# A change to a kernel

A Trainium2 kernel in raw Bass for eight cores. Each change is traced through the code before it is run; then its result is given, and at the end why.

## The inputs

From the reference program:

~~~python
kernel_name = 'mk_sandwich_d1_jaxref_2048_f7ac39'
def setup_inputs(seed: int = 0):
    np.random.seed(seed)
    _w = jnp.asarray
    def _L0_attn_setup():
        import jax, jax.numpy as jnp
        import numpy as np
        D_MODEL = 2048
        NUM_HEADS = 16
        DILATION = 2
        SEG = 512
        HEAD_DIM = D_MODEL // NUM_HEADS
        def _dilated_attention(x):
            B, N, D = x.shape
            w, r, H, hd = (SEG, DILATION, NUM_HEADS, HEAD_DIM)
            pad = -N % w
            x = jnp.pad(x, ((0, 0), (0, pad), (0, 0)))
            Np = N + pad
            nseg = Np // w
            s = w // r
            xs = x.reshape(B, nseg, w, H, hd).transpose(0, 1, 3, 2, 4)
            offsets = jnp.arange(H) % r
            idx = offsets[:, None] + jnp.arange(s)[None, :] * r
            g = jnp.take_along_axis(xs, idx[None, None, :, :, None], axis=3)
            scale = jnp.asarray(hd, x.dtype) ** (-0.5)
            scores = jnp.einsum('bnhqd,bnhkd->bnhqk', g, g) * scale
            attn = jax.nn.softmax(scores, axis=-1)
            out = jnp.einsum('bnhqk,bnhkd->bnhqd', attn, g)
            out_full = jnp.zeros((B, nseg, H, w, hd), dtype=x.dtype)
            out_full = out_full.at[:, :, jnp.arange(H)[:, None], idx, :].set(out)
            out_full = out_full.transpose(0, 1, 3, 2, 4).reshape(B, Np, D)
            return out_full[:, :N, :]
        key = jax.random.key(seed)
        x = jax.random.normal(key, (4, 8192, D_MODEL), dtype=jnp.float32)
        return {'x': x}
    _L0_attn_in = _L0_attn_setup()
    def _L0_ffn_setup():
        import jax, jax.numpy as jnp
        import numpy as np
        TOP_K = 2
        key = jax.random.key(seed)
        ks = jax.random.split(key, 6)
        B, S, H, F, E = (1, 2048, 2048, 1408, 8)
        Fs = 2 * F
        std = jnp.float32(0.02)
        return {'hidden_states': jax.random.normal(ks[0], (B, S, H), jnp.float32), 'gate_weight': jax.random.normal(ks[1], (E, H), jnp.float32) * std, 'gate_up_weights': jax.random.normal(ks[2], (E, 2 * F, H), jnp.float32) * std, 'down_weights': jax.random.normal(ks[3], (E, H, F), jnp.float32) * std, 'shared_gate_up': jax.random.normal(ks[4], (2 * Fs, H), jnp.float32) * std, 'shared_down': jax.random.normal(ks[5], (H, Fs), jnp.float32) * std}
    _L0_ffn_in = _L0_ffn_setup()
    _d = {
        "L0_attn_x": _L0_attn_in["x"],
        "L0_ffn_gate_weight": _L0_ffn_in["gate_weight"],
        "L0_ffn_gate_up_weights": _L0_ffn_in["gate_up_weights"],
        "L0_ffn_down_weights": _L0_ffn_in["down_weights"],
        "L0_ffn_shared_gate_up": _L0_ffn_in["shared_gate_up"],
        "L0_ffn_shared_down": _L0_ffn_in["shared_down"],
    }
    _x0 = _d["L0_attn_x"]
    _d["L0_attn_x"] = jax.random.normal(jax.random.fold_in(jax.random.key(seed), 1), (16, 2048, 2048), dtype=_x0.dtype)
    del _x0
    return _d
~~~

## The kernel

This version passes the check below. Parts that the changes do not touch are left out, as marked.

~~~python
import numpy as np
import ml_dtypes
from contextlib import ExitStack
import concourse.bass as bass
import concourse.mybir as mybir
from concourse.bass_utils import run_bass_kernel_spmd
F32 = mybir.dt.float32
BF16 = mybir.dt.bfloat16
F16 = mybir.dt.float16
I32 = mybir.dt.int32
AF = mybir.ActivationFunctionType
ALU = mybir.AluOpType
AX = mybir.AxisListType
D = 2048
T = 4096
TB = 256
NG = T // TB
HC = 16
NHG = 8
F = 1408
NF = 11
NE = 8
NR = 2 * T // TB + NE - 1
NB = 2 * NG + NR
R0 = NG
S0 = NG + NR
EPS = 1e-5
SCL = 128.0 ** -0.5
OOB = float(1 << 20)
VP = 130
C_W8, C_KB, C_JB, C_PC = 0, 16, 32, 72
C_N = C_PC + NF
def build_program():
    nc = bass.Bass("TRN2", target_bir_lowering=False)
    x_in = nc.dram_tensor("x", [T, D], F32, kind="ExternalInput").ap()
    wgu_in = nc.dram_tensor("wgu_in", [NE * NF * 128, 4096], F32, kind="ExternalInput").ap()
    wdn_in = nc.dram_tensor("wdn_in", [NE * 4 * 128, NF * 512], F32, kind="ExternalInput").ap()
    sgu_in = nc.dram_tensor("sgu_in", [2 * NF * 128, 4096], F32, kind="ExternalInput").ap()
    sdn_in = nc.dram_tensor("sdn_in", [2 * 4 * 128, NF * 512], F32, kind="ExternalInput").ap()
    gate_in = nc.dram_tensor("gate_in", [128, HC * NE], F32, kind="ExternalInput").ap()
    cmat_in = nc.dram_tensor("cmat_in", [128, 384], BF16, kind="ExternalInput").ap()
    cst_in = nc.dram_tensor("cst_in", [128, C_N], F32, kind="ExternalInput").ap()
    tok_in = nc.dram_tensor("tok_in", [128, T // 128], F32, kind="ExternalInput").ap()
    iota_in = nc.dram_tensor("iota_in", [128, 256], BF16, kind="ExternalInput").ap()
    out = nc.dram_tensor("out", [T, D], F32, kind="ExternalOutput").ap()
    x1_d = nc.dram_tensor("x1_d", [T, D], BF16, kind="Internal").ap()
    xn2_d = nc.dram_tensor("xn2_d", [T, D], BF16, kind="Internal").ap()
    xt_d = nc.dram_tensor("xt_d", [NG * 128, HC * TB], BF16, kind="Internal").ap()
    ysh_d = nc.dram_tensor("ysh_d", [T, D], F32, kind="Internal").ap()
    wdn_d = nc.dram_tensor("wdn_d", [NE * 4 * 128, NF * 512], BF16, kind="Internal").ap()
    sgu_d = nc.dram_tensor("sgu_d", [NF * 128, 4096], BF16, kind="Internal").ap()
    sdn_d = nc.dram_tensor("sdn_d", [4 * 128, NF * 512], BF16, kind="Internal").ap()
    yr_d = nc.dram_tensor("yr_d", [NR * TB, D], F32, kind="Internal").ap()
    base = (nc.sbuf_base + 63) // 64 * 64
    place = [base]
    def sb(name, cols, dt, at=None):
        size = cols * (2 if dt in (BF16, F16) else 4)
        if at is None:
            at = place[0]
            place[0] = at + (size + 31) // 32 * 32
        return nc.alloc_sbuf_tensor_at(name, [128, cols], dt, offset=at), at
    wgu = [sb(f"wgu{i}", 4096, BF16)[0] for i in range(NF)]
    wdn = [sb(f"wdn{i}", NF * 512, BF16)[0] for i in range(4)]
    xT, _ = sb("xT", HC * TB, BF16)
    act, _ = sb("act", NF * TB, BF16)
    sil = [sb(f"sil{i}", TB, F32)[0] for i in range(2)]
    sga, sga_at = sb("sga", TB, F32)
    xn, slot0 = sb("xn", 2 * NHG * VP, BF16)
    xnT, xnT_at = sb("xnT", NHG * TB, BF16)
    xb, xb_at = [], []
    for i in range(2):
        a, at = sb(f"xb{i}", 2 * D, BF16)
        xb.append(a)
        xb_at.append(at)
    pex, pts = [], []
    for i in range(2):
# ... lines 77 to 83 left out
    for i in range(3):
        a, at = sb(f"ys{i}", 1024, F32)
        ys.append(a)
        if i == 0:
            slot1 = at
    xr, yat = [], []
    for i in range(2):
        a, at = sb(f"xr{i}", 2 * D, BF16)
        xr.append(a)
        yat.append(sb(f"yat{i}", D, F32, at)[0])
    fy, fr1, fr2, fx1 = [], [], [], []
    for i, at in enumerate((slot0, slot1)):
        fy.append(sb(f"fy{i}", D, F32, at)[0])
        fr1.append(sb(f"fra{i}", D, F32, at + 8192)[0])
        fx1.append(sb(f"fx{i}", D, BF16, at + 16384)[0])
        fr2.append(sb(f"frb{i}", D, F32, at + 20480)[0])
    wix, _ = sb("wix", NR * 15, I32, tab_at)
    tix, _ = sb("tix", NR * 2, I32, tab_at + 2368)
    tmpa, _ = sb("tmpa", NR * NE, F32, xb_at[0])
    tmpb, _ = sb("tmpb", NR * NE, F32, xb_at[0] + 1280)
    tmpc, _ = sb("tmpc", 64 * NE, F32, xb_at[0] + 2560)
    tmpd, _ = sb("tmpd", 80, F32, xb_at[0] + 4608)
    tmpe, _ = sb("tmpe", 80, F32, xb_at[0] + 7040)
    tbe, _ = sb("tbe", 12 * 40, F32, xb_at[0] + 5120)
    ohl = [sb(f"ohl{i}", 4 * 128, F16, xnT_at + 1024 * i)[0] for i in range(4)]
    ohh = [sb(f"ohh{i}", 4 * 256, F16, xb_at[1] + 2048 * i)[0] for i in range(4)]
    iot, _ = sb("iot", 256, BF16, slot0)
    lst, _ = sb("lst", 256, F16, slot0 + 512)
    sel, _ = sb("sel", 2 * 2 * NR, F16, slot0 + 1024)
    qix, _ = sb("qix", 64, I32, slot0 + 1344)
    lo, _ = sb("lo", 64, F32, slot0 + 1600)
    hi, _ = sb("hi", 64, F32, slot0 + 1856)
    cmat, _ = sb("cmat", 384, BF16)
    gts, _ = sb("gts", HC * NE, BF16)
    cst, _ = sb("cst", C_N, F32)
    tok, _ = sb("tok", T // 128, F32)
    st1, _ = sb("st1", 48, F32)
    st2, _ = sb("st2", 24, F32)
    ln1, _ = sb("ln1", 8, F32)
    ln2, _ = sb("ln2", 16, F32)
    ln3, _ = sb("ln3", 8, F32)
    nmx, _ = sb("nmx", 16, F32)
    lg, _ = sb("lg", 16, F32)
    ex, _ = sb("ex", 16, F32)
    ra, _ = sb("ra", 16, F32)
    rb, _ = sb("rb", 16, F32)
    rc, _ = sb("rc", 16, F32)
    m1, _ = sb("m1", 16, F32)
    m2, _ = sb("m2", 16, F32)
    msk, _ = sb("msk", 16, BF16)
    rsm, _ = sb("rsm", 16, F32)
    cnt, _ = sb("cnt", 8, F32)
    eid, _ = sb("eid", 64, F32)
    rnk, _ = sb("rnk", 64, F32)
    cmb, _ = sb("cmb", 64, F32)
    rpo, _ = sb("rpo", 64, I32, sga_at)
    assert place[0] <= nc.sbuf_usable_end, (place[0], nc.sbuf_usable_end)
    def apx(t, off, dims):
        return bass.AP(t, off, [[t.shape[1], 128]] + [list(d) for d in dims])
    def drm(t, off, dims):
        return bass.AP(t.tensor, off, [list(d) for d in dims])
    IDN = cmat[:, 0:128]
    UPP = cmat[:, 128:256]
    ONE = cmat[:, 256:384]
    with ExitStack() as ctx:
        En = ctx.enter_context
        ps = [En(nc.psum_tensor(f"ps{i}", [128, 512], F32)) for i in range(8)]
        pst = [p[:, :].bitcast(BF16).tensor for p in ps]
        GU = [0, 1]
        SB = [2, 3, 4]
        TPB = 5
        DN = [6, 7]
        def xbk(j):
            return [5, 2, 3, 4] if j < NG - 1 else [5, 4, 3, 4]
        def sem(n):
            return En(nc.semaphore(n))
        p_nt, p_sc, p_pt, p_av = sem("p_nt"), sem("p_sc"), sem("p_pt"), sem("p_av")
        p_gu, p_dn, p_xt, p_gate, p_rank = (sem("p_gu"), sem("p_dn"), sem("p_xt"),
                                            sem("p_gate"), sem("p_rank"))
        p_oh, p_tix = sem("p_oh"), sem("p_tix")
# ... lines 164 to 170 left out
        v_msk, v_rk, v_plc, v_wix, v_rpo = (sem("v_msk"), sem("v_rk"), sem("v_plc"),
                                            sem("v_wix"), sem("v_rpo"))
        v_oh, v_lst, v_tix = sem("v_oh"), sem("v_lst"), sem("v_tix")
        v_ya, v_ln4, v_out = sem("v_ya"), sem("v_ln4"), sem("v_out")
        d_cst, d_gts = sem("d_cst"), sem("d_gts")
        d_x = [sem(f"d_x{i}") for i in range(2)]
        d_w = [sem(f"d_w{i}") for i in range(15)]
        d_iot = sem("d_iot")
        d_xr = [sem(f"d_xr{i}") for i in range(2)]
        d_fra = [sem(f"d_fra{i}") for i in range(2)]
        d_frb = [sem(f"d_frb{i}") for i in range(2)]
        d_x1 = [sem(f"d_x1s{i}") for i in range(2)]
        d_xn2 = [sem(f"d_xn2s{i}") for i in range(2)]
        d_xts = sem("d_xts")
        d_wdb, d_shb = sem("d_wdb"), sem("d_shb")
        d_ys = [sem(f"d_ys{i}") for i in range(3)]
        d_fl = [sem(f"d_fl{i}") for i in range(2)]
        d_xtl, d_xtt = sem("d_xtl"), sem("d_xtt")
        d_out = [sem(f"d_out{i}") for i in range(2)]
        GU4 = [2, 3, 1, 0]
        DN4 = [4, 5, 6, 7]
        def gu_bank(n):
            return ps[GU[n % 2] if n < NF * S0 else GU4[(n - NF * S0) % 4]]
        def dn_bank(n):
            return ps[DN[n % 2] if n < 8 * S0 else DN4[(n - 8 * S0) % 4]]
        def w_loads(B):
            return 1 if B < R0 else (B - R0 + 2 if B < S0 else NR + 2)
        block = En(nc.Block(no_gpsimd_drain=True))
        @block.tensor
        def _(t):
            def attn_transposes(g, tt):
                t.wait_ge(v_xn, g + 1)
                bank = (TPB, SB[0])[tt]
                if g > 0:
                    t.wait_ge(a_xt, 4 * (g - 2) + 1 + tt if g >= 2 else 0)
                for h in range(NHG):
                    i = t.transpose(apx(pst[bank], h * 128, [[1, 128]]),
                                    apx(xn, tt * NHG * VP + h * VP, [[1, 128]]), IDN)
                i.then_inc(p_nt, 1)
# ... lines 210 to 223 left out
            def prob_transposes(k, h):
                t.wait_ge(a_exp, 8 * k + h + 1)
                if h >= 1:
                    t.wait_ge(a_pt, 8 * k + h)
                for kc in range(2):
                    for qc in range(2):
                        i = t.transpose(apx(pst[TPB], kc * 256 + qc * 128, [[1, 128]]),
                                        pex[h % 2][:, qc * 256 + kc * 128: qc * 256 + kc * 128 + 128],
                                        IDN)
                i.then_inc(p_pt, 1)
            def attn_out(k, h):
                t.wait_ge(a_pt, 8 * k + h + 1)
                if h < 2:
                    t.wait_ge(a_dn, max(0, 8 * (k - 2)))
                else:
                    t.wait_ge(v_av, 8 * k + h - 1)
                bank = ps[DN[h % 2]]
# ... lines 241 to 247 left out
            def gate_up(B, i):
                n = NF * B + i
                t.wait_ge(d_w[i], 16 * w_loads(B))
                if n < NF * S0:
                    t.wait_ge(v_act, max(0, n - 1))
                elif n >= NF * S0 + 2:
                    t.wait_ge(v_act, n - 3)
                if i == 0:
                    if B < R0:
                        t.wait_ge(a_xt, 4 * (B + 1))
                    elif B < S0:
                        t.wait_ge(d_xtt, 32 * (B - R0 + 1))
                    else:
                        t.wait_ge(d_xtl, 16 * (B - S0 + 1))
                bank = gu_bank(n)
                for part in range(2):
                    for hc in range(HC):
                        m = t.matmul(bank[:, part * 256:(part + 1) * 256],
                                     wgu[i][:, hc * 256 + part * 128: hc * 256 + part * 128 + 128],
                                     xT[:, hc * 256:(hc + 1) * 256],
                                     start=(hc == 0), stop=(hc == HC - 1))
                m.then_inc(p_gu, 1)
            def down(B, i):
                n = 8 * B + i
                tt, h4 = divmod(i, 4)
                t.wait_ge(d_w[NF + h4], 16 * w_loads(B))
                if 2 <= n < 8 * S0:
                    t.wait_ge(a_dn, n - 1)
                elif 8 * S0 + 2 <= n < 8 * S0 + 4:
                    t.wait_ge(a_dn, n - 3)
                elif n >= 8 * S0 + 4:
                    t.wait_ge(v_ya, n - 3 - 8 * S0)
                if B + 2 < NG and i < 2:
                    t.wait_ge(v_av, 8 * (B + 2) + 7 + i)
                if i == 0:
                    t.wait_ge(v_act, NF * B + NF - 1)
                bank = dn_bank(n)
                for fc in range(NF):
                    if i == 0 and fc == NF - 1:
                        t.wait_ge(v_act, NF * B + NF)
                    m = t.matmul(bank[:, :],
                                 act[:, fc * 256 + tt * 128: fc * 256 + tt * 128 + 128],
                                 wdn[h4][:, fc * 512:(fc + 1) * 512],
                                 start=(fc == 0), stop=(fc == NF - 1))
                m.then_inc(p_dn, 1)
            def block_transposes(j, b):
# ... lines 294 to 306 left out
                for h in range(8):
                    i = t.transpose(apx(pst[bank], h * 128, [[1, 128]]),
                                    xr[j % 2][:, tt * D + half * 1024 + h * 128:
                                              tt * D + half * 1024 + h * 128 + 128], IDN)
                i.then_inc(p_xt, 1)
            def gate(g):
                t.wait_ge(a_xt, 4 * (g + 1))
                for tt in range(2):
                    for hc in range(HC):
                        i = t.matmul(ps[SB[1]][:, tt * 8: tt * 8 + 8],
                                     xT[:, hc * 256 + tt * 128: hc * 256 + tt * 128 + 128],
                                     gts[:, hc * 8:(hc + 1) * 8],
                                     start=(hc == 0), stop=(hc == HC - 1))
                i.then_inc(p_gate, 1)
            def ranks(g):
                t.wait_ge(v_msk, g + 1)
                t.wait_ge(a_xt, 4 * (g + 1))
                bank = ps[SB[2]]
                t.matmul(bank[:, 0:8], UPP, msk[:, 0:8], start=True, stop=True)
                t.matmul(bank[:, 8:16], UPP, msk[:, 8:16], start=True, stop=False)
                t.matmul(bank[:, 8:16], ONE, msk[:, 0:8], start=False, stop=True)
                t.matmul(bank[:, 16:24], ONE, msk[:, 0:8], start=True, stop=False)
                i = t.matmul(bank[:, 16:24], ONE, msk[:, 8:16], start=False, stop=True)
                i.then_inc(p_rank, 1)
# ... lines 331 to 344 left out
            def tokens_of_blocks():
                t.wait_ge(v_lst, 2)
                for h in range(2):
                    i = t.matmul(ps[SB[0]][:, 256: 256 + 2 * NR], lst[:, h * 128:(h + 1) * 128],
                                 sel[:, h * 2 * NR:(h + 1) * 2 * NR], start=(h == 0), stop=(h == 1))
                i.then_inc(p_tix, 1)
# ... lines 351 to 354 left out
            for k in range(NB + 2):
                B = k - 2
# ... lines 357 to 385 left out
        def _(s):
            def silu_part(B, i):
                n = NF * B + i
                s.wait_ge(p_gu, n + 1)
                s.wait_ge(v_act, max(0, n - 1))
                src = gu_bank(n)[:, 0:256]
                if B < R0:
                    s.activation(sil[n % 2][:, :], src, AF.Tanh, scale=0.5).then_inc(a_sil, 1)
                else:
                    s.activation(sil[n % 2][:, :], src, AF.Silu).then_inc(a_sil, 1)
            def attn_evict(g, tt):
                bank = (TPB, SB[0])[tt]
                s.wait_ge(p_nt, 2 * g + tt + 1)
                s.activation(apx(xnT, tt * 128, [[256, 8], [1, 128]]),
                             apx(pst[bank], 0, [[128, 8], [1, 128]]), AF.Copy).then_inc(a_nt, 1)
            def prob_evict(k, h):
                s.wait_ge(p_pt, 8 * k + h + 1)
                s.wait_ge(p_av, max(0, 8 * k + h - 1))
                s.activation(pts[h % 2][:, :], apx(pst[TPB], 0, [[1, 512]]),
                             AF.Copy).then_inc(a_pt, 1)
            def exps(k, h):
                s.wait_ge(v_nm, 8 * k + h + 1)
                s.wait_ge(p_pt, max(0, 8 * k + h - 1))
                o = 4 * (h % 3)
                for qc in range(2):
                    i = s.activation(pex[h % 2][:, qc * 256:(qc + 1) * 256],
                                     ps[SB[h % 3]][:, qc * 256:(qc + 1) * 256], AF.Exp,
                                     bias=nmx[:, o + 2 + qc: o + 3 + qc], scale=SCL)
                i.then_inc(a_exp, 1)
            def down_evict(B, i):
                n = 8 * B + i
                q = n // 2
                s.wait_ge(p_dn, n + 1)
                s.wait_ge(d_ys[q % 3], 16 * (q // 3))
                s.activation(ys[q % 3][:, (i % 2) * 512: (i % 2) * 512 + 512],
                             ps[DN[n % 2]][:, :], AF.Copy).then_inc(a_dn, 1)
            def block_evict(j, b):
                tt, half = divmod(b, 2)
                s.wait_ge(p_xt, 4 * j + b + 1)
                if b == 0 and j >= 1:
                    s.wait_ge(d_xts, 16 * min(j, NG))
                    s.wait_ge(p_gate, min(j, NG))
                s.activation(apx(xT, half * 8 * 256 + tt * 128, [[256, 8], [1, 128]]),
                             apx(pst[xbk(j)[b]], 0, [[128, 8], [1, 128]]), AF.Copy).then_inc(a_xt, 1)
            def attn_norm(k):
                s.wait_ge(v_ln2, k + 1)
                for tt in range(2):
                    a = yat[k % 2][:, tt * 1024:(tt + 1) * 1024]
                    s.activation(a, a, AF.Identity, bias=ln2[:, 14 + tt: 15 + tt],
                                 scale=ln2[:, 12 + tt: 13 + tt]).then_inc(a_yn, 1)
            def route_exp(g):
                s.wait_ge(v_rd, g + 1)
                s.wait_ge(v_plc, g)
                s.activation(ex[:, :], ra[:, :], AF.Exp).then_inc(a_rex, 1)
            def residual(g, tt):
                n = 2 * g + tt
                s.wait_ge(v_ln4, n + 1)
                s.activation(fr1[tt][:, :], fx1[tt][:, :], AF.Identity,
                             bias=ln3[:, 6 + tt: 7 + tt]).then_inc(a_res, 1)
            attn_evict(0, 0)
            attn_evict(0, 1)
            for k in range(NB + 2):
                B = k - 2
                for i in range(NF):
                    if B >= 0 and i >= 1:
                        silu_part(B, i - 1)
                    if k < NG and 2 <= i < 10:
                        prob_evict(k, i - 2)
                    if k < NG and i < 8:
                        exps(k, i)
                    if 2 <= k < NG + 2 and i == (6 if k < NG + 1 else 1):
                        route_exp(k - 2)
                    if B >= S0 + 1 and i == 1:
                        residual(B - 1 - S0, 1)
                for i in range(8):
# ... lines 461 to 468 left out
                    if i >= 1 and 0 <= B < S0:
                        down_evict(B, i - 1)
                    if i == (4 if B >= 0 else 7) and k < NG:
                        attn_norm(k)
                if 0 <= B < S0:
# ... lines 474 to 476 left out
        def _(v):
            own = [0]
            def mark(i):
                i.then_inc(v_own, 1)
                own[0] += 1
            def settle():
                v.wait_ge(v_own, own[0])
# ... lines 484 to 497 left out
            def row_max(k, h):
                o = 4 * (h % 3)
                v.wait_ge(p_sc, 8 * k + h + 1)
                mark(v.tensor_reduce(nmx[:, o: o + 2],
                                     apx(ps[SB[h % 3]], 0, [[256, 2], [1, 256]]),
                                     axis=AX.X, op=ALU.max, negate=True))
                settle()
                v.tensor_scalar(nmx[:, o + 2: o + 4], nmx[:, o: o + 2], SCL, None,
                                op0=ALU.mult).then_inc(v_nm, 1)
# ... lines 507 to 521 left out
            def attn_evict(k, h):
                bank = ps[DN[h % 2]]
                v.wait_ge(p_av, 8 * k + h + 1)
                if h == 0 and k >= 2:
                    v.wait_ge(d_xn2[k % 2], 32 * (k // 2))
                    v.wait_ge(p_xt, 4 * (k - 1))
                mark(v.reciprocal(nmx[:, 12 + 2 * (h % 2): 14 + 2 * (h % 2)],
                                  apx(bank, 128, [[129, 2]])))
                settle()
                v.tensor_tensor(apx(yat[k % 2], h * 128, [[1024, 2], [1, 128]]),
                                apx(bank, 0, [[129, 2], [1, 128]]),
                                apx(nmx, 12 + 2 * (h % 2), [[1, 2], [0, 128]]),
                                op=ALU.mult).then_inc(v_av, 1)
            def ln1_stats(g, c):
                if c == 0:
                    v.wait_ge(d_x[g % 2], 32 * (g // 2 + 1))
                mark(v.bn_stats(st1[:, c * 6:(c + 1) * 6], xb[g % 2][:, c * 512:(c + 1) * 512]))
# ... lines 539 to 603 left out
            def two(buf):
                return apx(buf, 0, [[8, 2], [1, 8]])
            def per_tile(buf, o):
                return apx(buf, o, [[1, 2], [0, 8]])
            def logits(g):
                v.wait_ge(p_gate, g + 1)
                v.wait_ge(v_plc, g)
                v.tensor_copy(lg[:, :], ps[SB[1]][:, 0:16]).then_inc(v_lg, 1)
# ... lines 612 to 678 left out
            def split_ranks(g, n):
                def cols(buf):
                    return apx(buf, 2 * g, [[32, 2], [1, 2 * n]])
                v.wait_ge(v_plc, g + n)
                mark(v.tensor_scalar(cols(qix), cols(rnk), 1.0 / 128, -63.5 / 128,
                                     op0=ALU.mult, op1=ALU.add))
                settle()
                mark(v.scalar_tensor_tensor(cols(lo), cols(qix), -128.0, cols(rnk),
                                            op0=ALU.mult, op1=ALU.add))
                mark(v.scalar_tensor_tensor(cols(hi), cols(eid), 32.0, cols(qix),
                                            op0=ALU.mult, op1=ALU.add))
                settle()
            def one_hots(g):
                if g >= 4:
                    v.wait_ge(p_oh, g - 3)
                for u in range(4):
                    n = 32 * (u // 2) + 2 * g + u % 2
                    mark(v.tensor_scalar(ohl[g % 4][:, u * 128:(u + 1) * 128], iot[:, 0:128],
                                         lo[:, n: n + 1], tok[:, 2 * g + u % 2: 2 * g + u % 2 + 1],
                                         op0=ALU.is_equal, op1=ALU.mult))
                    i = v.tensor_scalar(ohh[g % 4][:, u * 256:(u + 1) * 256], iot[:, :],
                                        hi[:, n: n + 1], None, op0=ALU.is_equal)
                    if u < 3:
                        mark(i)
                settle()
                i.then_inc(v_oh, 1)
            def tb(n, w=NR):
                return tbe[:, n * 40: n * 40 + w]
            def blk(n):
                return apx(tbe, n * 40, [[1, NR], [0, NE]])
            def exv(n):
                return apx(tbe, n * 40, [[0, NR], [1, NE]])
            A3 = apx(tmpa, 0, [[NE, NR], [1, NE]])
            B3 = apx(tmpb, 0, [[NE, NR], [1, NE]])
            def blocks_table1():
# ... lines 714 to 721 left out
                for step in range(1, NE):
                    src = 0 if step == 1 else 1
                    mark(v.tensor_tensor(tbe[:, 40 + step: 41 + step], tbe[:, step: step + 1],
                                         tbe[:, src * 40 + step - 1: src * 40 + step], op=ALU.add))
                    settle()
                mark(v.tensor_copy(tbe[:, 40:41], tbe[:, 0:1]))
                settle()
                mark(v.tensor_tensor(tb(2, 8), tb(1, 8), tb(0, 8), op=ALU.subtract))
            def blocks_table2():
                mark(v.tensor_tensor(A3, apx(cst, C_JB, [[1, NR], [0, NE]]), exv(1), op=ALU.is_ge))
                settle()
                mark(v.tensor_reduce(tb(3), A3, axis=AX.X, op=ALU.add))
                settle()
                mark(v.memset(tbe[:, 4 * 40: 4 * 40 + 1], 0.0))
                mark(v.tensor_tensor(tbe[:, 4 * 40 + 1: 4 * 40 + NR], tbe[:, 3 * 40 + 1: 3 * 40 + NR],
                                     tbe[:, 3 * 40: 3 * 40 + NR - 1], op=ALU.is_equal))
                mark(v.tensor_tensor(A3, blk(3), apx(cst, C_JB, [[0, NR], [1, NE]]),
                                     op=ALU.is_equal))
                settle()
                mark(v.scalar_tensor_tensor(tb(5), tb(3), float(NE), tb(4),
                                            op0=ALU.is_ge, op1=ALU.max))
                mark(v.tensor_tensor(B3, A3, exv(2), op=ALU.mult))
                settle()
                mark(v.tensor_scalar(tb(5), tb(5), OOB, None, op0=ALU.mult))
                mark(v.tensor_reduce(tb(6), B3, axis=AX.X, op=ALU.add))
                settle()
# ... lines 748 to 752 left out
                mark(v.tensor_tensor(apx(wix, 0, [[15, NR], [1, NF]]),
                                     apx(tbe, 7 * 40, [[1, NR], [0, NF]]),
                                     apx(cst, C_PC, [[0, NR], [1, NF]]), op=ALU.add))
                i = v.tensor_tensor(apx(wix, NF, [[15, NR], [1, 4]]),
                                    apx(tbe, 8 * 40, [[1, NR], [0, 4]]),
                                    apx(cst, C_PC, [[0, NR], [1, 4]]), op=ALU.add)
                settle()
                i.then_inc(v_wix, 1)
            def blocks_table3():
# ... lines 762 to 764 left out
                mark(v.tensor_reduce(tb(10), B3, axis=AX.X, op=ALU.add))
                mark(v.tensor_scalar(tb(9), tb(9), float(TB), None, op0=ALU.mult))
                settle()
                mark(v.tensor_tensor(tb(10), tb(10), tb(9), op=ALU.subtract))
# ... lines 769 to 779 left out
                for h in range(2):
                    i = v.tensor_scalar(sel[:, h * 2 * NR:(h + 1) * 2 * NR], tmpd[:, 0: 2 * NR],
                                        cst[:, C_PC + h: C_PC + h + 1], None, op0=ALU.is_equal)
                    if h == 0:
                        mark(i)
                settle()
                i.then_inc(v_lst, 1)
            def lists_out():
                v.wait_ge(p_oh, NG)
                v.tensor_copy(lst[:, :], ps[SB[0]][:, 0:256]).then_inc(v_lst, 1)
            def tokens_out():
                v.wait_ge(p_tix, 1)
                v.scalar_tensor_tensor(tix[:, :], ps[SB[0]][:, 256: 256 + 2 * NR], float(T // 2),
                                       tmpe[:, 0: 2 * NR], op0=ALU.add,
                                       op1=ALU.add).then_inc(v_tix, 1)
            def rows_of_tokens():
                C3 = apx(tmpc, 0, [[NE, 64], [1, NE]])
                mark(v.tensor_tensor(C3, apx(eid, 0, [[1, 64], [0, NE]]),
                                     apx(cst, C_JB, [[0, 64], [1, NE]]), op=ALU.is_equal))
                settle()
                mark(v.tensor_tensor(C3, C3, apx(tbe, 2 * 40, [[0, 64], [1, NE]]), op=ALU.mult))
                settle()
                mark(v.tensor_reduce(tmpd[:, 0:64], C3, axis=AX.X, op=ALU.add))
                settle()
                v.scalar_tensor_tensor(rpo[:, :], tmpd[:, 0:64], float(TB), rnk[:, :],
                                       op0=ALU.mult, op1=ALU.add).then_inc(v_rpo, 1)
            def routed_sum(g, tt, c, q):
                n = 2 * g + tt
                if q == 0:
                    if c == 0:
                        v.wait_ge(d_fl[tt], 32 * (g + 1))
                    v.wait_ge((d_fra, d_frb)[c][tt], 16 * (g + 1))
                    settle()
                a = slice(q * 512, (q + 1) * 512)
                mark(v.scalar_tensor_tensor(fy[tt][:, a], (fr1, fr2)[c][tt][:, a],
                                            cmb[:, 32 * c + n: 32 * c + n + 1], fy[tt][:, a],
                                            op0=ALU.mult, op1=ALU.add))
            def shared_sum(B, i):
                tt, h4 = divmod(i, 4)
                n = 8 * B + i
                a = fy[tt][:, h4 * 512:(h4 + 1) * 512]
                settle()
                v.wait_ge(p_dn, n + 1)
                v.tensor_tensor(a, a, dn_bank(n)[:, :], op=ALU.add).then_inc(v_ya, 1)
                v.wait_ge(v_ya, n + 1 - 8 * S0)
                mark(v.bn_stats(st1[:, i * 6:(i + 1) * 6], a))
            def last_stats1(g, tt):
                settle()
                mark(v.bn_aggr(ln3[:, 2 * tt: 2 * tt + 2], st1[:, tt * 24:(tt + 1) * 24]))
                settle()
                mark(v.tensor_scalar(rsm[:, 12:13], ln3[:, 2 * tt + 1: 2 * tt + 2], EPS, None,
                                     op0=ALU.add))
                inv_sqrt(ln3[:, 4 + tt: 5 + tt], 1, 0, 1)
            def last_stats2(g, tt):
                inv_sqrt(ln3[:, 4 + tt: 5 + tt], 1, 1, 3)
                v.scalar_tensor_tensor(ln3[:, 6 + tt: 7 + tt], ln3[:, 2 * tt: 2 * tt + 1], -1.0,
                                       ln3[:, 4 + tt: 5 + tt], op0=ALU.mult,
                                       op1=ALU.mult).then_inc(v_ln4, 1)
            def last_sum(g, tt, q):
                if q == 0:
                    v.wait_ge(a_res, 2 * g + tt + 1)
                a = slice(q * 512, (q + 1) * 512)
                i = v.scalar_tensor_tensor(fr2[tt][:, a], fy[tt][:, a], ln3[:, 4 + tt: 5 + tt],
                                           fr1[tt][:, a], op0=ALU.mult, op1=ALU.add)
                if q < 3:
                    mark(i)
                else:
                    settle()
                    i.then_inc(v_out, 1)
# ... lines 849 to 854 left out
            for k in range(NB + 2):
                B = k - 2
# ... lines 857 to 933 left out
        def _(g):
            top_gu = g.to_reg(NE * NF * 128 - 1)
            top_dn = g.to_reg(NE * 4 * 128 - 1)
            top_tok = g.to_reg(T - 1)
            top_yr = g.to_reg(NR * TB - 1)
            def load_x(n):
                for tt in range(2):
                    g.dma_start(xb[n % 2][:, tt * D:(tt + 1) * D],
                                x_in[n * TB + tt * 128: n * TB + tt * 128 + 128, :]
                                ).then_inc(d_x[n % 2], 16)
            def load_first(i):
                if i < NF:
                    g.dma_start(wgu[i][:, :],
                                sgu_in[i * 128:(i + 1) * 128, :]).then_inc(d_w[i], 16)
                else:
                    o = (i - NF) * 128
                    g.dma_start(wdn[i - NF][:, :], sdn_in[o: o + 128, :]).then_inc(d_w[i], 16)
            def cast_down(n):
                g.dma_start(wdn_d[n * 128:(n + 1) * 128, :],
                            wdn_in[n * 128:(n + 1) * 128, :]).then_inc(d_wdb, 16)
            def cast_shared(i):
                if i < NF:
                    g.dma_start(sgu_d[i * 128:(i + 1) * 128, :],
                                sgu_in[(NF + i) * 128:(NF + i + 1) * 128, :]).then_inc(d_shb, 16)
                else:
                    o = (i - NF) * 128
                    g.dma_start(sdn_d[o: o + 128, :],
                                sdn_in[512 + o: 512 + o + 128, :]).then_inc(d_shb, 16)
            def load_second(i):
                if i < NF:
                    g.dma_start(wgu[i][:, :], sgu_d[i * 128:(i + 1) * 128, :]).then_inc(d_w[i], 16)
                else:
                    o = (i - NF) * 128
                    g.dma_start(wdn[i - NF][:, :], sdn_d[o: o + 128, :]).then_inc(d_w[i], 16)
            def slab_free(B, i):
                if i < NF:
                    g.wait_ge(p_gu, NF * B + i + 1)
                else:
                    g.wait_ge(p_dn, 8 * B + 4 + i - NF + 1)
            def load_routed(j, i):
                r = j - R0
                ix = bass.IndirectOffsetOnAxis(wix[:, r * 15 + i: r * 15 + i + 1], 0)
                if i < NF:
                    g.indirect_dma_start(wgu[i][:, :], None, wgu_in[:, :], ix,
                                         bounds_check=top_gu,
                                         oob_is_err=False).then_inc(d_w[i], 16)
                else:
                    g.indirect_dma_start(wdn[i - NF][:, :], None, wdn_d[:, :], ix,
                                         bounds_check=top_dn,
                                         oob_is_err=False).then_inc(d_w[i], 16)
            def fetch_rows(j):
                r = j - R0
                if r >= 2:
                    g.wait_ge(d_xtt, 32 * (r - 1))
                for tt in range(2):
                    g.indirect_dma_start(
                        xr[j % 2][:, tt * D:(tt + 1) * D], None, xn2_d[:, :],
                        bass.IndirectOffsetOnAxis(tix[:, 2 * r + tt: 2 * r + tt + 1], 0),
                        bounds_check=top_tok, oob_is_err=False).then_inc(d_xr[j % 2], 16)
            def fetch_results(n):
                tt = n % 2
                for c in range(2):
                    if n >= 2 and c == 0:
                        g.wait_ge(v_out, n - 1)
                    if n >= 2 and c == 1:
                        g.wait_ge(d_out[tt], 16 * (n // 2))
                    g.indirect_dma_start(
                        (fr1, fr2)[c][tt][:, :], None, yr_d[:, :],
                        bass.IndirectOffsetOnAxis(rpo[:, 32 * c + n: 32 * c + n + 1], 0),
                        bounds_check=top_yr, oob_is_err=False).then_inc((d_fra, d_frb)[c][tt], 16)
            load_x(0)
            g.dma_start(gts[:, :], gate_in[:, :]).then_inc(d_gts, 16)
            load_x(1)
            for k in range(NG - 2):
                for i in ((0, 1, 2, 3, 4, 5, 6), (7, 8, 9, 10, 11), (12, 13, 14))[k:k + 1]:
                    for n in i:
                        load_first(n)
                g.wait_ge(d_x1[k % 2], 32 * (k // 2 + 1))
                g.wait_ge(v_xn2, 2 * k + 2)
                load_x(k + 2)
                if k >= 2:
                    for n in range((k - 2) * 32 // 12, (k - 1) * 32 // 12):
                        cast_down(n)
            g.wait_ge(v_wix, 1)
            for j in range(R0, S0):
                for i in range(15):
                    if j == R0 and i == 3:
                        g.wait_ge(v_tix, 1)
                        g.wait_ge(p_xt, 4 * NG)
                        for p in range(2):
                            g.wait_ge(d_xn2[p], 32 * (NG // 2))
                        fetch_rows(j)
                    if i == (10 if j == R0 else 0) and j + 1 < S0:
                        fetch_rows(j + 1)
                    if i == NF and j == R0:
                        g.wait_ge(d_wdb, 16 * 4 * NE)
                    slab_free(j - 1, i)
                    load_routed(j, i)
                for i in {1: range(4), 2: range(4, 8), 5: range(8, 12),
                          6: range(12, 15)}.get(j - R0, ()):
                    cast_shared(i)
            g.wait_ge(d_shb, 16 * 15)
            for i in range(15):
                slab_free(S0 - 1, i)
                load_second(i)
            g.wait_ge(v_rpo, 1)
            n_half = 4 * S0
            for p in range(3):
                g.wait_ge(d_ys[p], 16 * len(range(p, n_half, 3)))
            for n in range(2 * NG):
                fetch_results(n)
        @block.sync
        def _(y):
            def store_half(B, q4):
                q = 4 * B + q4
                tt, half = divmod(q4, 2)
                y.wait_ge(a_dn, 8 * B + 2 * q4 + 2)
                if B < R0:
                    dst = drm(ysh_d, (B * TB + tt * 128) * D + half * 1024, [[D, 128], [1, 1024]])
                else:
                    dst = drm(yr_d, ((B - R0) * TB + tt * 128) * D + half * 1024,
                              [[D, 128], [1, 1024]])
                y.dma_start(dst, ys[q % 3][:, :]).then_inc(d_ys[q % 3], 16)
            def store_xt(g):
                y.wait_ge(a_xt, 4 * (g + 1))
                y.dma_start(xt_d[g * 128:(g + 1) * 128, :], xT[:, :]).then_inc(d_xts, 16)
            def store_rows(k, dst, src, done, landed):
                for tt in range(2):
                    y.wait_ge(done, 2 * k + tt + 1)
                    y.dma_start(dst[k * TB + tt * 128: k * TB + tt * 128 + 128, :],
                                src[:, tt * D:(tt + 1) * D]).then_inc(landed, 16)
            def transpose_rows(j):
                y.wait_ge(p_gu, NF * j)
                y.wait_ge(d_xr[j % 2], 32 * ((j - R0) // 2 + 1))
                for tt in range(2):
                    y.dma_start_transpose(apx(xT, tt * 128, [[256, HC], [1, 128]]),
                                          xr[j % 2][:, tt * D:(tt + 1) * D]).then_inc(d_xtt, 16)
            def load_last(n):
                tt = n % 2
                if n >= 2:
                    y.wait_ge(v_out, n - 1)
                y.dma_start(fy[tt][:, :], ysh_d[n * 128:(n + 1) * 128, :]).then_inc(d_fl[tt], 16)
                y.dma_start(fx1[tt][:, :], x1_d[n * 128:(n + 1) * 128, :]).then_inc(d_fl[tt], 16)
            def load_xt(g):
                y.wait_ge(p_gu, NF * (S0 + g))
                y.dma_start(xT[:, :], xt_d[g * 128:(g + 1) * 128, :]).then_inc(d_xtl, 16)
            def store_out(n):
                tt = n % 2
                y.wait_ge(v_out, n + 1)
                y.dma_start(out[n * 128:(n + 1) * 128, :], fr2[tt][:, :]).then_inc(d_out[tt], 16)
            y.dma_start(cmat[:, :], cmat_in[:, :]).then_inc(d_cst, 16)
            y.dma_start(cst[:, :], cst_in[:, :]).then_inc(d_cst, 16)
            y.dma_start(tok[:, :], tok_in[:, :]).then_inc(d_cst, 16)
            for k in range(S0 + 2):
                B = k - 2
                if B == S0 - 1:
                    load_xt(0)
                if R0 <= B + 1 < S0:
                    if B + 1 == R0:
                        y.wait_ge(d_xts, 16 * NG)
                    transpose_rows(B + 1)
                if B >= 0:
                    store_half(B, 0)
                    store_half(B, 1)
                if 1 <= k <= NG:
                    store_xt(k - 1)
                if k < NG:
                    store_rows(k, x1_d, xb[k % 2], v_x1, d_x1[k % 2])
                if B >= 0:
                    store_half(B, 2)
                if B >= 0 and k < S0 + 1:
                    store_half(B, 3)
                if k < NG:
                    store_rows(k, xn2_d, xr[k % 2], v_xn2, d_xn2[k % 2])
                if k == NG - 1:
                    y.wait_ge(d_x1[0], 32 * (NG // 2))
                    y.wait_ge(d_x1[1], 32 * (NG // 2))
                    y.wait_ge(v_av, 8 * NG)
                    y.dma_start(iot[:, :], iota_in[:, :]).then_inc(d_iot, 16)
            y.wait_ge(v_rpo, 1)
            y.wait_ge(d_x1[0], 32 * (NG // 2))
            y.wait_ge(d_x1[1], 32 * (NG // 2))
            n_half = 4 * R0
            y.wait_ge(d_ys[0], 16 * len(range(0, n_half, 3)))
            y.wait_ge(d_ys[1], 16 * len(range(1, n_half, 3)))
# ... lines 1119 to 1135 left out
    nc.finalize()
    return nc
def _columns():
    heads = list(range(0, 16, 2)) + list(range(1, 16, 2))
    return np.concatenate([np.arange(h * 128, (h + 1) * 128) for h in heads])
def _rows():
    seg = np.concatenate([np.arange(0, 512, 2), np.arange(1, 512, 2)])
    return np.concatenate([s * 512 + seg for s in range(T // 512)])
def _constants():
    cmat = np.zeros((128, 384), np.float32)
    cmat[:, 0:128] = np.eye(128)
    cmat[:, 128:256] = np.triu(np.ones((128, 128)), 1)
    cmat[:, 256:384] = 1.0
    p = np.arange(128)[:, None]
    cst = np.zeros((128, C_N), np.float32)
    cst[:, C_W8:C_W8 + 16] = np.tile(8 - np.arange(8), 2)
    cst[:, C_KB:C_KB + 16] = TB * np.arange(16)
    cst[:, C_JB:C_JB + NR] = np.arange(NR)
    cst[:, C_PC:C_PC + NF] = p + 128 * np.arange(NF)
    tok = (p + 128 * np.arange(T // 128) - T // 2).astype(np.float32)
    iota = np.tile(np.arange(256), (128, 1)).astype(ml_dtypes.bfloat16)
    return cmat.astype(ml_dtypes.bfloat16), cst, tok, iota
def _gate_up_slabs(w, cols):
    n = w.shape[0]
    w = w[:, :, cols].reshape(n, 2, NF, 128, HC, 128)
    return np.ascontiguousarray(w.transpose(0, 2, 5, 4, 1, 3)).reshape(n * NF * 128, 4096)
def _down_slabs(w, cols):
    n = w.shape[0]
    w = w[:, cols, :].reshape(n, 4, 512, NF, 128)
    return np.ascontiguousarray(w.transpose(0, 1, 4, 3, 2)).reshape(n * 4 * 128, NF * 512)
# ... lines 1166 to 1169 left out
    wgu = _gate_up_slabs(np.asarray(L0_ffn_gate_up_weights, dtype=np.float32), cols)
    wdn = _down_slabs(np.asarray(L0_ffn_down_weights, dtype=np.float32), cols)
# ... lines 1172 to 1195 left out
~~~

## The check

Each version is built for the chip and then run in the instruction-level simulator with its race detector on. The run must end, and the outputs must be finite and agree with the reference within bounds. A version can fail by a data race, a semaphore race, a deadlock, NaN or inf, wrong values, a read of memory that it has not written, or a refusal by the build. The simulator fills memory that was never written with NaN and refuses most reads of bytes that still belong to an earlier tile. The race detector takes semaphore waits and drains, with what follows from them, as order. Queue order serves between TensorE's matmuls and transposes, except in the row-tile case below; on another engine it does not order a compute instruction's write after an earlier compute instruction's read, whatever the distance. It also counts as data races, when nothing orders them, two engines on one PSUM bank and 32-partition quadrant, reads included; two matmuls from different row tiles of one tiling mode into one bank and quadrant; and two Pool instructions in which different Q7 cores both read or both write the same 16 partitions, the cores being counted from each operand's start partition. A wait on an engine's compute instruction covers its earlier compute instructions. Most reads of SBUF or PSUM bytes last written under another tensor's name are refused, padding included.

## Change 1, to the kernel above

~~~diff
--- before.py
+++ after.py
@@ -107,6 +107,7 @@
     tbe, _ = sb("tbe", 12 * 40, F32, xb_at[0] + 5120)
     ohl = [sb(f"ohl{i}", 4 * 128, F16, xnT_at + 1024 * i)[0] for i in range(4)]
     ohh = [sb(f"ohh{i}", 4 * 256, F16, xb_at[1] + 2048 * i)[0] for i in range(4)]
+    xTb, _ = sb("xTb", HC * TB, BF16, xb_at[1])
     iot, _ = sb("iot", 256, BF16, slot0)
     lst, _ = sb("lst", 256, F16, slot0 + 512)
     sel, _ = sb("sel", 2 * 2 * NR, F16, slot0 + 1024)
@@ -185,7 +186,9 @@
         d_wdb, d_shb = sem("d_wdb"), sem("d_shb")
         d_ys = [sem(f"d_ys{i}") for i in range(3)]
         d_fl = [sem(f"d_fl{i}") for i in range(2)]
-        d_xtl, d_xtt = sem("d_xtl"), sem("d_xtt")
+        d_fx = [sem(f"d_fx{i}") for i in range(2)]
+        d_xtl = sem("d_xtl")
+        d_xtt = [sem(f"d_xtt{i}") for i in range(2)]
         d_out = [sem(f"d_out{i}") for i in range(2)]
         GU4 = [2, 3, 1, 0]
         DN4 = [4, 5, 6, 7]
@@ -194,7 +197,9 @@
         def dn_bank(n):
             return ps[DN[n % 2] if n < 8 * S0 else DN4[(n - 8 * S0) % 4]]
         def w_loads(B):
-            return 1 if B < R0 else (B - R0 + 2 if B < S0 else NR + 2)
+            return 1 if B < R0 else (B - R0 + 3 if B < S0 else NR + 3)
+        def xt_of(B):
+            return xTb if R0 <= B < S0 and (B - R0) % 2 == 0 else xT
         block = En(nc.Block(no_gpsimd_drain=True))
         @block.tensor
         def _(t):
@@ -256,7 +261,7 @@
                     if B < R0:
                         t.wait_ge(a_xt, 4 * (B + 1))
                     elif B < S0:
-                        t.wait_ge(d_xtt, 32 * (B - R0 + 1))
+                        t.wait_ge(d_xtt[B % 2], 32 * ((B - R0) // 2 + 1))
                     else:
                         t.wait_ge(d_xtl, 16 * (B - S0 + 1))
                 bank = gu_bank(n)
@@ -264,7 +269,7 @@
                     for hc in range(HC):
                         m = t.matmul(bank[:, part * 256:(part + 1) * 256],
                                      wgu[i][:, hc * 256 + part * 128: hc * 256 + part * 128 + 128],
-                                     xT[:, hc * 256:(hc + 1) * 256],
+                                     xt_of(B)[:, hc * 256:(hc + 1) * 256],
                                      start=(hc == 0), stop=(hc == HC - 1))
                 m.then_inc(p_gu, 1)
             def down(B, i):
@@ -440,6 +445,7 @@
             def residual(g, tt):
                 n = 2 * g + tt
                 s.wait_ge(v_ln4, n + 1)
+                s.wait_ge(d_fx[tt], 16 * (g + 1))
                 s.activation(fr1[tt][:, :], fx1[tt][:, :], AF.Identity,
                              bias=ln3[:, 6 + tt: 7 + tt]).then_inc(a_res, 1)
             attn_evict(0, 0)
@@ -732,7 +738,8 @@
                 settle()
                 mark(v.tensor_reduce(tb(3), A3, axis=AX.X, op=ALU.add))
                 settle()
-                mark(v.memset(tbe[:, 4 * 40: 4 * 40 + 1], 0.0))
+                mark(v.tensor_scalar(tbe[:, 4 * 40: 4 * 40 + 1], tbe[:, 3 * 40: 3 * 40 + 1], 0.0,
+                                     None, op0=ALU.is_equal))
                 mark(v.tensor_tensor(tbe[:, 4 * 40 + 1: 4 * 40 + NR], tbe[:, 3 * 40 + 1: 3 * 40 + NR],
                                      tbe[:, 3 * 40: 3 * 40 + NR - 1], op=ALU.is_equal))
                 mark(v.tensor_tensor(A3, blk(3), apx(cst, C_JB, [[0, NR], [1, NE]]),
@@ -807,7 +814,7 @@
                 n = 2 * g + tt
                 if q == 0:
                     if c == 0:
-                        v.wait_ge(d_fl[tt], 32 * (g + 1))
+                        v.wait_ge(d_fl[tt], 16 * (g + 1))
                     v.wait_ge((d_fra, d_frb)[c][tt], 16 * (g + 1))
                     settle()
                 a = slice(q * 512, (q + 1) * 512)
@@ -960,7 +967,10 @@
                     g.dma_start(sdn_d[o: o + 128, :],
                                 sdn_in[512 + o: 512 + o + 128, :]).then_inc(d_shb, 16)
             def load_second(i):
-                if i < NF:
+                if i < 5:
+                    g.dma_start(wgu[i][:, :],
+                                sgu_in[(NF + i) * 128:(NF + i + 1) * 128, :]).then_inc(d_w[i], 16)
+                elif i < NF:
                     g.dma_start(wgu[i][:, :], sgu_d[i * 128:(i + 1) * 128, :]).then_inc(d_w[i], 16)
                 else:
                     o = (i - NF) * 128
@@ -970,6 +980,12 @@
                     g.wait_ge(p_gu, NF * B + i + 1)
                 else:
                     g.wait_ge(p_dn, 8 * B + 4 + i - NF + 1)
+            def load_zero(i):
+                if i < NF:
+                    g.dma_start(wgu[i][:, :], wgu_in[i * 128:(i + 1) * 128, :]).then_inc(d_w[i], 16)
+                else:
+                    o = (i - NF) * 128
+                    g.dma_start(wdn[i - NF][:, :], wdn_d[o: o + 128, :]).then_inc(d_w[i], 16)
             def load_routed(j, i):
                 r = j - R0
                 ix = bass.IndirectOffsetOnAxis(wix[:, r * 15 + i: r * 15 + i + 1], 0)
@@ -984,7 +1000,7 @@
             def fetch_rows(j):
                 r = j - R0
                 if r >= 2:
-                    g.wait_ge(d_xtt, 32 * (r - 1))
+                    g.wait_ge(d_xtt[j % 2], 32 * (r // 2))
                 for tt in range(2):
                     g.indirect_dma_start(
                         xr[j % 2][:, tt * D:(tt + 1) * D], None, xn2_d[:, :],
@@ -1012,28 +1028,38 @@
                 g.wait_ge(v_xn2, 2 * k + 2)
                 load_x(k + 2)
                 if k >= 2:
-                    for n in range((k - 2) * 32 // 12, (k - 1) * 32 // 12):
-                        cast_down(n)
+                    for n in range(3 * (k - 2), 3 * (k - 1)):
+                        if n < 4 * NE:
+                            cast_down(n)
+                        else:
+                            cast_shared(NF + n - 4 * NE)
+            for i in range(15):
+                if i == 8:
+                    g.wait_ge(v_tix, 1)
+                    g.wait_ge(p_xt, 4 * NG)
+                    for p in range(2):
+                        g.wait_ge(d_xn2[p], 32 * (NG // 2))
+                    fetch_rows(R0)
+                if i == NF:
+                    g.wait_ge(d_wdb, 16 * 4 * NE)
+                slab_free(R0 - 1, i)
+                load_zero(i)
+            fetch_rows(R0 + 1)
             g.wait_ge(v_wix, 1)
-            for j in range(R0, S0):
+            for i in range(15):
+                g.wait_ge(d_w[i], 16 * 2)
+                load_routed(R0, i)
+            for j in range(R0 + 1, S0):
+                if j + 1 < S0:
+                    fetch_rows(j + 1)
                 for i in range(15):
-                    if j == R0 and i == 3:
-                        g.wait_ge(v_tix, 1)
-                        g.wait_ge(p_xt, 4 * NG)
-                        for p in range(2):
-                            g.wait_ge(d_xn2[p], 32 * (NG // 2))
-                        fetch_rows(j)
-                    if i == (10 if j == R0 else 0) and j + 1 < S0:
-                        fetch_rows(j + 1)
-                    if i == NF and j == R0:
-                        g.wait_ge(d_wdb, 16 * 4 * NE)
                     slab_free(j - 1, i)
                     load_routed(j, i)
-                for i in {1: range(4), 2: range(4, 8), 5: range(8, 12),
-                          6: range(12, 15)}.get(j - R0, ()):
+                for i in {1: (5, 6, 7), 2: (8, 9, 10)}.get(j - R0, ()):
                     cast_shared(i)
-            g.wait_ge(d_shb, 16 * 15)
             for i in range(15):
+                if i == 5:
+                    g.wait_ge(d_shb, 16 * 10)
                 slab_free(S0 - 1, i)
                 load_second(i)
             g.wait_ge(v_rpo, 1)
@@ -1063,17 +1089,20 @@
                     y.dma_start(dst[k * TB + tt * 128: k * TB + tt * 128 + 128, :],
                                 src[:, tt * D:(tt + 1) * D]).then_inc(landed, 16)
             def transpose_rows(j):
-                y.wait_ge(p_gu, NF * j)
+                if j == R0 + 1:
+                    y.wait_ge(d_xts, 16 * NG)
+                if j > R0:
+                    y.wait_ge(p_gu, NF * (j - 1))
                 y.wait_ge(d_xr[j % 2], 32 * ((j - R0) // 2 + 1))
                 for tt in range(2):
-                    y.dma_start_transpose(apx(xT, tt * 128, [[256, HC], [1, 128]]),
-                                          xr[j % 2][:, tt * D:(tt + 1) * D]).then_inc(d_xtt, 16)
+                    y.dma_start_transpose(apx(xt_of(j), tt * 128, [[256, HC], [1, 128]]),
+                                          xr[j % 2][:, tt * D:(tt + 1) * D]).then_inc(d_xtt[j % 2], 16)
             def load_last(n):
                 tt = n % 2
                 if n >= 2:
                     y.wait_ge(v_out, n - 1)
                 y.dma_start(fy[tt][:, :], ysh_d[n * 128:(n + 1) * 128, :]).then_inc(d_fl[tt], 16)
-                y.dma_start(fx1[tt][:, :], x1_d[n * 128:(n + 1) * 128, :]).then_inc(d_fl[tt], 16)
+                y.dma_start(fx1[tt][:, :], x1_d[n * 128:(n + 1) * 128, :]).then_inc(d_fx[tt], 16)
             def load_xt(g):
                 y.wait_ge(p_gu, NF * (S0 + g))
                 y.dma_start(xT[:, :], xt_d[g * 128:(g + 1) * 128, :]).then_inc(d_xtl, 16)
@@ -1088,10 +1117,10 @@
                 B = k - 2
                 if B == S0 - 1:
                     load_xt(0)
-                if R0 <= B + 1 < S0:
-                    if B + 1 == R0:
-                        y.wait_ge(d_xts, 16 * NG)
-                    transpose_rows(B + 1)
+                if B == R0 - 1:
+                    transpose_rows(R0)
+                if R0 <= B < S0 - 2:
+                    transpose_rows(B + 2)
                 if B >= 0:
                     store_half(B, 0)
                     store_half(B, 1)
@@ -1103,6 +1132,8 @@
                     store_half(B, 2)
                 if B >= 0 and k < S0 + 1:
                     store_half(B, 3)
+                if B == R0 - 1:
+                    transpose_rows(R0 + 1)
                 if k < NG:
                     store_rows(k, xn2_d, xr[k % 2], v_xn2, d_xn2[k % 2])
                 if k == NG - 1:
~~~

### Trace

1. The diff in order.
- `xTb`, 8192 bytes of BF16 at `xb_at[1]`.
- `d_fx[2]` is new, and `d_xtt` becomes a pair.
- `w_loads` rises by one from R0 on; `xt_of` picks `xTb` for even routed blocks.
- `gate_up` waits on the parity semaphore and reads `xt_of(B)`.
- `residual` waits on `d_fx`; `routed_sum` waits 16 per group on `d_fl`.
- `tbe` column 160 becomes a compare instead of a zero.
- `load_second` casts slabs 0 to 4 straight from `sgu_in`.
- `load_zero` is new; the Pool main loop and cast schedule are rewritten.
- `fetch_rows`, `transpose_rows`, `load_last` and the sync loop follow the new semaphores.

2. Numbers: NG=16, R0=16, NR=39, S0=55, NF=11. Routed blocks are 16 to 54; blocks 16, 18, ..., 54 use `xTb`, and 17, ..., 53 use `xT`.

3. `xTb` shares its bytes exactly with `xb[1]` and with `ohh[0..3]` (4 × 2048). Can the transpose of block 16 overwrite one-hots that TensorE still reads? `transpose_rows(16)` waits `d_xr[0] >= 32`, raised by `fetch_rows(16)`, which Pool issues after `g.wait_ge(v_tix, 1)`. `tokens_out` raises `v_tix` after `p_tix`; `tokens_of_blocks` waits `v_lst` 2; `lists_out` waits `p_oh` 16. The one-hot reads are finished by then, so the chain orders them. Both transposes cover offsets `tt*128` with 16 rows of 256, thus all 4096 columns are written under the name `xTb`, and `gate_up` waits 32.

4. From `slot0`, `xn` takes 4160 bytes, `xnT` 4096 and `xb0` 8192, so `xTb` spans 16448 to 24640. It meets `fx1[0]` (16384 to 20480) and `fr2[0]` (20480 to 28672). Does a final load overtake block 54, the last reader? The printed sync loop ends with `store_half(54, 2)`, which waits `a_dn` 438; those downs come after `gate_up(54)` on TensorE. The call sites of `load_last` are in left-out lines 1119 to 1135, after that point of the queue. `fr2[0]` is filled by Pool only after all three `d_ys` totals. Both overlaps are ordered.

5. Slab counts. `load_first` gives 16, `load_zero` 32, `load_routed(16)` 48, `load_routed(54)` 41 × 16, `load_second` 42 × 16. `w_loads(16)` = 3, `w_loads(54)` = 41, `w_loads(55)` = 42. They agree. `load_zero(i)` follows `slab_free(15, i)`: `p_gu` 166 for i=0, and `p_dn` 128 for i=14. The write-after-write between zero and routed load is closed by `g.wait_ge(d_w[i], 16 * 2)`.

6. What does block 16 compute with if its indirect load is skipped? Column 160 is 1 only when `tb(3)[0]` equals 0, i.e. expert 0; `tb(5)` then becomes OOB and the slab keeps rows `i*128` of `wgu_in` and `o` of `wdn_d`, which are expert 0's. If expert 0 has no blocks, `tb(3)[0]` is positive and the load happens. The compare follows the `settle()` after the reduce into `tb(3)`, and another `settle()` comes before `tb(5)`. Lines 748 to 752, which use `tb(5)`, are left out and unchanged. The down source is ready: `d_wdb` 512 is awaited at i=11.

7. Cast counts: k=2 gives n 0 to 2, k=12 gives 30 to 32, k=13 gives 33 to 35. That is 32 `cast_down` and `cast_shared(11..14)`. Later j=17 adds 5, 6, 7 and j=18 adds 8, 9, 10: ten in all, and the wait is 160. `load_second` reads `sgu_d` only for 5 to 10 and `sdn_d` for 11 to 14, both after that wait. No slab is missing.

8. Transposes into `xT`. `transpose_rows(17)` waits `d_xts` 256, `p_gu` 176 and `d_xr[1]` 32. Block 15's reads and the saved copies are complete; gate 15's reads precede the routing chain to `v_tix`, which precedes `fetch_rows(17)`. In the middle, j=18 waits `p_gu` 187 (block 16 done with `xTb`). Last, j=54 waits `p_gu` 583, through block 52, the previous `xTb` user. `load_xt(0)` waits `p_gu` 605, after block 53 and 54. All transposes sit on one issuing queue; the Trainium skill's DMA page warns about transposing streams on different queues, and the Pool gathers here do not transpose.

9. `xr` reuse: `fetch_rows(18)` waits `d_xtt[0]` 32, and `fetch_rows(54)` waits 608 = 19 transposed pairs, r=0 to 36. `fetch_rows(17)` into `xr[1]` comes after Pool's waits on `p_xt` 64 and both `d_xn2`. Could a parity count be filled by a later transpose? `transpose_rows(j+2)` needs `p_gu` of block j, whose `gate_up` took the full count first, so no.

10. Can the new Pool order lock? Pool waits `p_gu` up to 173 before `v_tix`; `gate_up(15)` needs only `d_w` 16, `a_xt` and `v_act`. Sync holds at `transpose_rows(16)` before `store_half(15, 0)`. Pool's wait `p_dn` 128 needs `a_dn` 126, hence q=62, whose `ys` slot needs q=59's store, from block 14, already issued. Block 15's stores then run before `transpose_rows(17)`, whose `d_xr[1]` follows `load_zero(14)`. At k=18 sync needs `p_gu` 187 and `fetch_rows(18)`; Pool reaches it after issuing `load_routed(16)` without needing block 16's stores. At k=19, `p_gu` 198 needs block 17's slabs, freed by block 16, whose stores were all queued at k=18. The exact place of `tokens_of_blocks` is left out, but block 16 could not start before `v_tix` previously either. No cycle is found.

11. Tail semaphores: `load_last(n)` for n≥2 waits `v_out` n−1, and `last_sum` waits `a_res`, which follows `d_fx`. Each of `d_fl` and `d_fx` has one DMA outstanding per tile slot, so 16(g+1) is exact. `routed_sum` touches `fy` and the gathered rows, not `fx1`; the only printed reader of `fx1`, `residual`, waits `d_fx` itself.

12. Legality: Pool casts F32 to BF16, which the skill assigns to that path; `load_zero` repeats the form of `load_first`. The compare reads and writes F32 in SBUF in one-column slices. Three semaphores are added and no fresh SBUF space is taken.

13. No fault survives. The riskiest access is the transpose into `xTb` over the one-hots, closed by `g.wait_ge(v_tix, 1)` ahead of `fetch_rows(R0)`. The remaining doubt lies in the left-out tail and TensorE schedule. The forecast is a pass.

Verdict before the run: it passes the check (chance of passing: 88 in 100).

### Result

The version passed the check. It also gave the right result on a Trainium2 chip.

## Why change 1 passed

A near version failed with a semaphore race:

~~~text
SemaphoreRace: Pool (I-51514) waits for semaphore $182 d_xtt >= 64, which can be met by SP (I-53197) (incremented it to 48), SP (I-53198) (incremented it to 64) and also by SP (I-53198) (incremented it to 64), SP (I-53201) (incremented it to 80): on hardware the wait may pass after either.
~~~

From that version to this one:

~~~diff
--- before.py
+++ after.py
@@ -188,5 +188,6 @@
         d_fl = [sem(f"d_fl{i}") for i in range(2)]
         d_fx = [sem(f"d_fx{i}") for i in range(2)]
-        d_xtl, d_xtt = sem("d_xtl"), sem("d_xtt")
+        d_xtl = sem("d_xtl")
+        d_xtt = [sem(f"d_xtt{i}") for i in range(2)]
         d_out = [sem(f"d_out{i}") for i in range(2)]
         GU4 = [2, 3, 1, 0]
@@ -261,5 +262,5 @@
                         t.wait_ge(a_xt, 4 * (B + 1))
                     elif B < S0:
-                        t.wait_ge(d_xtt, 32 * (B - R0 + 1))
+                        t.wait_ge(d_xtt[B % 2], 32 * ((B - R0) // 2 + 1))
                     else:
                         t.wait_ge(d_xtl, 16 * (B - S0 + 1))
@@ -1000,5 +1001,5 @@
                 r = j - R0
                 if r >= 2:
-                    g.wait_ge(d_xtt, 32 * (r - 1))
+                    g.wait_ge(d_xtt[j % 2], 32 * (r // 2))
                 for tt in range(2):
                     g.indirect_dma_start(
@@ -1096,5 +1097,5 @@
                 for tt in range(2):
                     y.dma_start_transpose(apx(xt_of(j), tt * 128, [[256, HC], [1, 128]]),
-                                          xr[j % 2][:, tt * D:(tt + 1) * D]).then_inc(d_xtt, 16)
+                                          xr[j % 2][:, tt * D:(tt + 1) * D]).then_inc(d_xtt[j % 2], 16)
             def load_last(n):
                 tt = n % 2
~~~

The riskiest place is letting the transposes run one routed block ahead into two alternating buffers, because two blocks' transposes can then be in flight together. The line that keeps the counts exact is `d_xtt = [sem(f"d_xtt{i}") for i in range(2)]`, with the increment `.then_inc(d_xtt[j % 2], 16)`.

With one `d_xtt`, the near version's Pool wait in `fetch_rows` for block 18 is `32 * (r - 1)` = 32, and for block 19 it is 64. The message reports a wait for 64 that increments to 48 and 64 can meet, or ones to 64 and 80. Each transpose adds 16 in queue order, so the 48 and 64 are block 17's two transposes and the 80 is block 18's first, which waits for block 16's matmuls (`p_gu` 187) and not for block 17's transposes. A DMA's 16 arrives as separate steps from engines that finish independently (the Trainium skill, "DMA: Bandwidth & Descriptors"), so a later transfer can fill the count while an earlier one is unfinished.

In the passing version each parity has its own count. `transpose_rows(j)` waits `p_gu` for `NF * (j - 1)`, so `gate_up(j - 2)` has already taken that parity's full total before block j adds to it. The unchanged parent also had a single `d_xtt`. There `y.wait_ge(p_gu, NF * j)` protected it: block j's transposes started only after block j−1's matmuls, which had waited for the whole count.

The trace in hindsight. The forecast was right. Step 9 decided it: it asked whether a later transpose could fill a parity count, and closed that with the `p_gu` wait.

Step 4 is right in "`xTb` spans 16448 to 24640". `xn` is 2·8·130·2 = 4160 bytes, `xnT` is 8·256·2 = 4096, and `xb0` is 2·2048·2 = 8192. With `xn` a whole number of 32 bytes, the sum 16448 and the end 24640 hold.

Step 8 says "block 15's reads and the saved copies are complete", and `p_gu` 176 and `d_xts` 256 bear it out.

Steps 4, 6 and 10 leaned on left-out lines: the tail's call sites, the use of `tb(5)`, and the place of `tokens_of_blocks`. The result settles those doubts for this build, and the chip run gave the right result too.

To carry over. When a change lets DMAs of successive blocks be in flight together, check that, for every wait on the earlier block's full count, each increment the wait does not count is ordered after the wait or after the increments it counts; one semaphore per in-flight slot, with a wait on the slot's last reader before reuse, does this.
